# Placement of the vector engine's semaphore waits around the masked-max step in attention and the layer-norm statistics in the FFN, with small filler memsets

A Trainium2 kernel in raw Bass, reviewed for correctness before it was run.

## The reference

~~~python
import numpy as np
import jax
import jax.numpy as jnp
def _softmax(x, axis=-1):
    return jax.nn.softmax(x, axis=axis)
def _gelu(x):
    return jax.nn.gelu(x, approximate=True)
def _silu(x):
    return jax.nn.silu(x)
def _sigmoid(x):
    return jax.nn.sigmoid(x)
def _layernorm(x, axis=-1, eps=1e-05):
    m = jnp.mean(x, axis=axis, keepdims=True)
    v = jnp.var(x, axis=axis, keepdims=True)
    return (x - m) / jnp.sqrt(v + eps)
def _scatter_add(tgt, idx, src, axis=0):
    return tgt.at[idx].add(src)
def _segment_sum(src, seg, n):
    return jax.ops.segment_sum(src, seg, n)
kernel_name = 'mk_seq_postln_d1_jaxref_r8_838479'
def setup_inputs(seed: int=0):
    np.random.seed(seed)
    _w = jnp.asarray
    def _L0_attn_setup():
        import jax, jax.numpy as jnp
        import numpy as np
        HIDDEN = 512
        N_HEADS = 32
        KV_HEADS = 8
        HEAD_DIM = 128
        LOW_RANK = 64
        TOP_K_ROPE = 32
        ROPE_THETA = 10000.0
        B, S = (2, 256)
        GROUPS = N_HEADS // KV_HEADS
        _half = HEAD_DIM // 2
        _m = np.ones(_half, dtype=bool)
        _m[:TOP_K_ROPE] = False
        _m = np.concatenate([_m, _m])
        NOPE_MASK = np.tile(_m, KV_HEADS)
        ROPE_IDX = jnp.asarray(np.where(~NOPE_MASK)[0])
        NOPE_IDX = jnp.asarray(np.where(NOPE_MASK)[0])
        R_DIM = int((~NOPE_MASK).sum())
        C_DIM = LOW_RANK * KV_HEADS
        def _rope_tables(seq_len, dtype):
            inv_freq = 1.0 / ROPE_THETA ** (np.arange(0, HEAD_DIM, 2, dtype=np.float32) / HEAD_DIM)
            pos = np.arange(seq_len, dtype=np.float32)
            freqs = np.outer(pos, inv_freq)
            emb = np.concatenate([freqs, freqs], axis=-1)
            return (jnp.asarray(np.cos(emb), dtype), jnp.asarray(np.sin(emb), dtype))
        def _rotate_half(x):
            x1, x2 = (x[..., :HEAD_DIM // 2], x[..., HEAD_DIM // 2:])
            return jnp.concatenate([-x2, x1], axis=-1)
        key = jax.random.key(seed)
        ks = jax.random.split(key, 7)
        s = 0.02
        return {'hidden_states': jax.random.normal(ks[0], (B, S, HIDDEN), jnp.float32), 'Wq': jax.random.normal(ks[1], (N_HEADS * HEAD_DIM, HIDDEN), jnp.float32) * s, 'Wkr': jax.random.normal(ks[2], (R_DIM, HIDDEN), jnp.float32) * s, 'Wdk': jax.random.normal(ks[3], (C_DIM, HIDDEN), jnp.float32) * s, 'Wupk': jax.random.normal(ks[4], (KV_HEADS * HEAD_DIM - R_DIM, C_DIM), jnp.float32) * s, 'Wupv': jax.random.normal(ks[5], (KV_HEADS * HEAD_DIM, C_DIM), jnp.float32) * s, 'Wo': jax.random.normal(ks[6], (HIDDEN, N_HEADS * HEAD_DIM), jnp.float32) * s}
    _L0_attn_in = _L0_attn_setup()
    def _L0_ffn_setup():
        import jax, jax.numpy as jnp
        import numpy as np
        GROUP = 64
        def dequant_q40(w, s, out_features, in_features):
            msb = w >> 4
            lsb = (w & 15 ^ 8) - 8
            g = jnp.concatenate([msb, lsb], axis=1).reshape(-1, GROUP)
            deq = g.astype(s.dtype) * s[:, None]
            return deq.reshape(out_features, in_features)
        key = jax.random.key(seed)
        ks = jax.random.split(key, 7)
        dim, hidden = (512, 1376)
        B, S = (2, 256)
        def packed(k, din, dout):
            return jax.random.randint(k, (din * dout // GROUP // 2, GROUP), -128, 128, dtype=jnp.int32)
        def scales(k, din, dout):
            return (jax.random.uniform(k, (din * dout // GROUP,), dtype=jnp.float32) + 0.5) * 0.01
        x = jax.random.normal(ks[0], (B, S, dim), dtype=jnp.float32)
        w1 = packed(ks[1], dim, hidden)
        s1 = scales(ks[2], dim, hidden)
        w2 = packed(ks[3], hidden, dim)
        s2 = scales(ks[4], hidden, dim)
        w3 = packed(ks[5], dim, hidden)
        s3 = scales(ks[6], dim, hidden)
        return {'x': x, 'w1': w1, 's1': s1, 'w2': w2, 's2': s2, 'w3': w3, 's3': s3}
    _L0_ffn_in = _L0_ffn_setup()
    _d = {'L0_attn_hidden_states': _L0_attn_in['hidden_states'], 'L0_attn_Wq': _L0_attn_in['Wq'], 'L0_attn_Wkr': _L0_attn_in['Wkr'], 'L0_attn_Wdk': _L0_attn_in['Wdk'], 'L0_attn_Wupk': _L0_attn_in['Wupk'], 'L0_attn_Wupv': _L0_attn_in['Wupv'], 'L0_attn_Wo': _L0_attn_in['Wo'], 'L0_ffn_w1': _L0_ffn_in['w1'], 'L0_ffn_s1': _L0_ffn_in['s1'], 'L0_ffn_w2': _L0_ffn_in['w2'], 'L0_ffn_s2': _L0_ffn_in['s2'], 'L0_ffn_w3': _L0_ffn_in['w3'], 'L0_ffn_s3': _L0_ffn_in['s3']}
    _x0 = _d['L0_attn_hidden_states']
    _d['L0_attn_hidden_states'] = jax.random.normal(jax.random.fold_in(jax.random.key(seed), 1), (2, 1024, 512), dtype=_x0.dtype)
    del _x0
    return _d
def reference(L0_attn_hidden_states, L0_attn_Wq, L0_attn_Wkr, L0_attn_Wdk, L0_attn_Wupk, L0_attn_Wupv, L0_attn_Wo, L0_ffn_w1, L0_ffn_s1, L0_ffn_w2, L0_ffn_s2, L0_ffn_w3, L0_ffn_s3):
    def _L0_attn_ref(hidden_states, Wq, Wkr, Wdk, Wupk, Wupv, Wo):
        import jax, jax.numpy as jnp
        import numpy as np
        HIDDEN = 512
        N_HEADS = 32
        KV_HEADS = 8
        HEAD_DIM = 128
        LOW_RANK = 64
        TOP_K_ROPE = 32
        ROPE_THETA = 10000.0
        B, S = (2, 256)
        GROUPS = N_HEADS // KV_HEADS
        _half = HEAD_DIM // 2
        _m = np.ones(_half, dtype=bool)
        _m[:TOP_K_ROPE] = False
        _m = np.concatenate([_m, _m])
        NOPE_MASK = np.tile(_m, KV_HEADS)
        ROPE_IDX = jnp.asarray(np.where(~NOPE_MASK)[0])
        NOPE_IDX = jnp.asarray(np.where(NOPE_MASK)[0])
        R_DIM = int((~NOPE_MASK).sum())
        C_DIM = LOW_RANK * KV_HEADS
        def _rope_tables(seq_len, dtype):
            inv_freq = 1.0 / ROPE_THETA ** (np.arange(0, HEAD_DIM, 2, dtype=np.float32) / HEAD_DIM)
            pos = np.arange(seq_len, dtype=np.float32)
            freqs = np.outer(pos, inv_freq)
            emb = np.concatenate([freqs, freqs], axis=-1)
            return (jnp.asarray(np.cos(emb), dtype), jnp.asarray(np.sin(emb), dtype))
        def _rotate_half(x):
            x1, x2 = (x[..., :HEAD_DIM // 2], x[..., HEAD_DIM // 2:])
            return jnp.concatenate([-x2, x1], axis=-1)
        bsz, q_len, _ = hidden_states.shape
        dt = hidden_states.dtype
        q = (hidden_states @ Wq.T).reshape(bsz, q_len, N_HEADS, HEAD_DIM).transpose(0, 2, 1, 3)
        k_r0 = hidden_states @ Wkr.T
        key_flat = jnp.zeros((bsz, q_len, KV_HEADS * HEAD_DIM), dt).at[..., ROPE_IDX].set(k_r0)
        k = key_flat.reshape(bsz, q_len, KV_HEADS, HEAD_DIM).transpose(0, 2, 1, 3)
        cos, sin = _rope_tables(q_len, dt)
        cos, sin = (cos[None, None], sin[None, None])
        q = q * cos + _rotate_half(q) * sin
        k = k * cos + _rotate_half(k) * sin
        k_r = k.transpose(0, 2, 1, 3).reshape(bsz, q_len, KV_HEADS * HEAD_DIM)[..., ROPE_IDX]
        c_kv = hidden_states @ Wdk.T
        k_c = c_kv @ Wupk.T
        v = (c_kv @ Wupv.T).reshape(bsz, q_len, KV_HEADS, HEAD_DIM).transpose(0, 2, 1, 3)
        key_full = jnp.zeros((bsz, q_len, KV_HEADS * HEAD_DIM), dt).at[..., NOPE_IDX].set(k_c).at[..., ROPE_IDX].set(k_r)
        k = key_full.reshape(bsz, q_len, KV_HEADS, HEAD_DIM).transpose(0, 2, 1, 3)
        k = jnp.repeat(k, GROUPS, axis=1)
        v = jnp.repeat(v, GROUPS, axis=1)
        scale = 1.0 / jnp.sqrt(jnp.asarray(HEAD_DIM, dt))
        scores = jnp.einsum('bhqd,bhkd->bhqk', q, k) * scale
        causal = jnp.tril(jnp.ones((q_len, q_len), bool))
        scores = jnp.where(causal[None, None], scores, jnp.asarray(-1000000000.0, dt))
        attn = jax.nn.softmax(scores, axis=-1)
        out = jnp.einsum('bhqk,bhkd->bhqd', attn, v)
        out = out.transpose(0, 2, 1, 3).reshape(bsz, q_len, N_HEADS * HEAD_DIM)
        return out @ Wo.T
    def _L0_ffn_ref(x, w1, s1, w2, s2, w3, s3):
        import jax, jax.numpy as jnp
        import numpy as np
        GROUP = 64
        def dequant_q40(w, s, out_features, in_features):
            msb = w >> 4
            lsb = (w & 15 ^ 8) - 8
            g = jnp.concatenate([msb, lsb], axis=1).reshape(-1, GROUP)
            deq = g.astype(s.dtype) * s[:, None]
            return deq.reshape(out_features, in_features)
        dim = x.shape[-1]
        hidden = w1.shape[0] * w1.shape[1] * 2 // dim
        W1 = dequant_q40(w1, s1, hidden, dim)
        W3 = dequant_q40(w3, s3, hidden, dim)
        W2 = dequant_q40(w2, s2, dim, hidden)
        a = jnp.einsum('bsd,hd->bsh', x, W1)
        b = jnp.einsum('bsd,hd->bsh', x, W3)
        h = jax.nn.silu(a) * b
        return jnp.einsum('bsh,dh->bsd', h, W2)
    x = L0_attn_hidden_states
    x = _layernorm(x + _L0_attn_ref(x, L0_attn_Wq, L0_attn_Wkr, L0_attn_Wdk, L0_attn_Wupk, L0_attn_Wupv, L0_attn_Wo), axis=-1)
    x = _layernorm(x + _L0_ffn_ref(x, L0_ffn_w1, L0_ffn_s1, L0_ffn_w2, L0_ffn_s2, L0_ffn_w3, L0_ffn_s3), axis=-1)
    return x
_drawn_inputs = setup_inputs
def setup_inputs(seed=0):
    import zlib
    import numpy as np
    out = dict(_drawn_inputs(seed))
    spreads = {}
    factors = {'L0_attn_Wq': 8.0, 'L0_attn_Wkr': 8.0, 'L0_attn_Wupk': 8.0}
    for name, (base, spread) in spreads.items():
        noise = np.random.default_rng([zlib.crc32(name.encode()), seed]).standard_normal(out[name].shape)
        drawn = base * np.exp(spread * noise) if base else spread * noise
        out[name] = jnp.asarray(drawn.astype(out[name].dtype))
    for name, factor in factors.items():
        out[name] = (out[name] * factor).astype(out[name].dtype)
    return out
~~~

## The kernel before

This version passed the check below.

Parts that the change does not touch are left out, as marked.

~~~python
from contextlib import ExitStack
import numpy as np
import concourse.bass as bass
from concourse import mybir
F32 = mybir.dt.float32
F32R = mybir.dt.float32r
I32 = mybir.dt.int32
ALU = mybir.AluOpType
ACT = mybir.ActivationFunctionType
B, S, D = 2, 1024, 512
HEADS, KV, HD = 32, 8, 128
GQ = HEADS // KV
GROUPS = B * KV
C = 512
F = 1376
P = 128
DC = D // P
TB = 512
NBLK = B * S // TB
QT = S // P
FT = (F + P - 1) // P
HI, LO = 0, 1
PASSES = ((HI, HI), (HI, LO), (LO, HI))
SCALE = float(1.0 / np.sqrt(np.float32(HD)))
MASKED = -1.0e30
EPS = 1e-5
CELLS = QT * GQ
LAG = 3
STEPS = 40
S_RING = 4
PT_UNITS = 3
# ... lines 32 to 38 left out
PIECES = 48
def unit_of(i, j0):
    return i if i < 4 else 4 + 2 * (i - 4) + j0 // 4
UNITS = 12
UNIT_TILE = [0, 1, 2, 3, 4, 4, 5, 5, 6, 6, 7, 7]
# ... lines 44 to 64 left out
USES = use_numbers(False)[1]
# ... lines 66 to 70 left out
def program(nc, x, xT, wqT, wkrT, wdkT, wupkT, wupvT, woT, w1p, s1p, w3p, s3p, w2p, s2p, cosT, sinT, shifts, out):
    xs_d = nc.dram_tensor("xs_d", [NBLK, P, 2, DC, TB], F32).ap()
    k_d = nc.dram_tensor("k_d", [GROUPS // 4, 4, P, 2, S], F32).ap()
    v_d = nc.dram_tensor("v_d", [GROUPS, P, QT, 2, HD], F32).ap()
    y_d = nc.dram_tensor("y_d", [B, QT, P, D], F32).ap()
    x1_d = nc.dram_tensor("x1_d", [NBLK, 4, P, D], F32).ap()
    x1s_d = nc.dram_tensor("x1s_d", [NBLK, P, 2, DC, TB], F32).ap()
# ... lines 78 to 90 left out
def stage_a(nc, x, xT, wkrT, wdkT, wupkT, wupvT, cosT, sinT, xs_d, k_d, v_d, y_d):
    with ExitStack() as ctx:
        def sb(name, shape, dt):
            return ctx.enter_context(nc.sbuf_tensor(name, shape, dt))
        def sem(name):
            return ctx.enter_context(nc.semaphore(name))
# ... lines 97 to 110 left out
        RING = 5
        bank = [ctx.enter_context(nc.psum_tensor(f"a_ps{i}", [P, TB], F32)) for i in range(RING)]
# ... lines 113 to 124 left out
        WEIGHTS = [(wdkT, None, wdk), (wkrT, None, wkr), (wupkT, None, wupk), (wupvT, 0, wupv), (wupvT, 1, wupv)]
        NW = len(WEIGHTS)
        CG, RG, NG, VG, GROUPS_A = 0, 4, 8, 12, 20
# ... lines 128 to 225 left out
                for quad in range(2):
                    if quad == 1:
                        dve.wait_ge(rope_done, 4 * t + 2)
                    for k in range(2):
                        g = RG + 2 * quad + k
                        dve.wait_ge(mm, GROUPS_A * t + g + 1 + MM0)
                        nc.vector.tensor_tensor(rt[:, 2 * k], bank[g % RING][:], cos_t, ALU.mult).then_inc(rope_t, 1)
                        nc.vector.tensor_tensor(rt[:, 2 * k + 1], bank[g % RING][:], sin_t, ALU.mult).then_inc(bank_free, 1)
                    dve.wait_ge(rope_t, 4 * t + 2 * quad + 2)
                    dve.wait_ge(bank_free, GROUPS_A * t + RG + 2 * quad + 2 + FREE0)
                    for k, (a, b, op) in enumerate(((0, 3, ALU.subtract), (2, 1, ALU.add))):
                        dve.wait_ge(kr_lo, 4 * t + 2 * quad + k + 1)
                        nc.vector.tensor_tensor(kf[:, k], rt[:, a], rt[:, b], op).then_inc(rope_done, 1)
                for n in range(4):
                    dve.wait_ge(part_hi, GROUPS_A * t + NG + n + 1)
                    nc.vector.tensor_tensor(ks[:, n, LO], bank[(NG + n) % RING][:], ks[:, n, HI],
                                            ALU.subtract).then_inc(bank_free, 1)
                for n in range(8):
                    dve.wait_ge(part_hi, GROUPS_A * t + VG + n + 1)
                    nc.vector.tensor_tensor(vs[:, n % 2, :, LO, :], bank[(VG + n) % RING][:].rearrange("p (g d) -> p g d", g=4),
                                            vs[:, n % 2, :, HI, :], ALU.subtract).then_inc(bank_free, 1)
        @block.tensor
        def _(pe):
            pe.sem_inc(mm, MM0)
            def group(t, g, pairs):
                pe.wait_ge(bank_free, GROUPS_A * t + g + 1)
                three_pass(nc, bank[g % RING][:], pairs).then_inc(mm, 1)
            def project(w, m, src):
                return [(lambda p, k=k: w(p)[:, k, m * P:(m + 1) * P], lambda p, k=k: src[:, p, k]) for k in range(DC)]
            with pe.Fori(0, NBLK) as t:
                pe.wait_ge(x_lo, t + 1 + XLO0)
                pe.wait_ge(w_lo, 1)
                for m in range(4):
                    group(t, CG + m, project(weight_part(0), m, xs))
                pe.wait_ge(w_lo, 2)
                for m in range(4):
                    group(t, RG + m, project(weight_part(1), m, xs))
                pe.wait_ge(w_lo, 3)
                pe.wait_ge(bank_free, GROUPS_A * t + CG + 4 + FREE0)
                for m in range(4):
                    group(t, NG + m, project(weight_part(2), m, cs))
                pe.wait_ge(w_lo, NW)
                for n in range(8):
                    w, tt = weight_part(3 + n % 2), n // 2
                    group(t, VG + n, [(lambda p, k=k: cs[:, p, k, tt * P:(tt + 1) * P], lambda p, k=k: w(p)[:, k])
                                      for k in range(DC)])
def stage_b(nc, wqT, woT, cosT, sinT, xs_d, k_d, v_d, y_d):
    with ExitStack() as ctx:
        def sb(name, shape, dt):
            return ctx.enter_context(nc.sbuf_tensor(name, shape, dt))
        def sem(name):
            return ctx.enter_context(nc.semaphore(name))
        xs = sb("b_xs", [P, 2, DC, TB], F32R)
        kt = sb("b_kt", [P, 2, S], F32R)
        vt = sb("b_vt", [P, QT, 2, HD], F32R)
        wraw = sb("b_wraw", [P, 2, 512], F32)
        wq = sb("b_wq", [P, GQ, 2, DC, HD], F32R)
        wo = sb("b_wo", [P, GQ, 2, D], F32R)
        qs = sb("b_qs", [P, 2, GQ, 2, TB], F32R)
        sw = sb("b_sw", [P, TB], F32)
        qf = sb("b_qf", [P, TB], F32)
        cosq = sb("b_cos", [P, S], F32)
        sinq = sb("b_sin", [P, S], F32)
        mask = sb("b_mask", [P, S], F32)
        ident = sb("b_ident", [P, P], F32)
        sc = sb("b_sc", [P, S_RING, S], F32)
        nmax = sb("b_nmax", [P, S_RING], F32)
        rsum = sb("b_rsum", [P, S_RING], F32)
        rinv = sb("b_rinv", [P, S_RING], F32)
        pt = sb("b_pt", [P, PT_UNITS, 2, 4, GQ * P], F32R)
        ot = sb("b_ot", [P, 2, 2, GQ * P], F32R)
        ys = sb("b_ys", [P, 2, D], F32)
        sps = [ctx.enter_context(nc.psum_tensor(f"b_sps{i}", [P, S], F32)) for i in range(2)]
        tps = [ctx.enter_context(nc.psum_tensor(f"b_tps{i}", [P, 4, P], F32)) for i in range(2)]
        bank = [ctx.enter_context(nc.psum_tensor(f"b_ps{i}", [P, 512], F32)) for i in range(2)]
        tab_in, masked = sem("b_tab_in"), sem("b_masked")
        k_in, v_in, xs_in = sem("b_k_in"), sem("b_v_in"), sem("b_xs_in")
        w_in = [sem("b_w_in0"), sem("b_w_in1")]
        w_hi, w_lo = sem("b_w_hi"), sem("b_w_lo")
        y_in, y_out = [sem("b_y_in0"), sem("b_y_in1")], [sem("b_y_out0"), sem("b_y_out1")]
        s_done = sem("b_s_done")
        sc_done = sem("b_sc_done")
        exp_done, rinv_done, norm_done = sem("b_exp_done"), sem("b_rinv_done"), sem("b_norm_done")
        t_done = sem("b_t_done")
        pt_hi, pt_lo = sem("b_pt_hi"), sem("b_pt_lo")
        q_mm = sem("b_q_mm")
        sw_done, sin_done, add_done = sem("b_sw_done"), sem("b_sin_done"), sem("b_add_done")
        q_hi, q_lo = sem("b_q_hi"), sem("b_q_lo")
        pv_done, ot_hi, wo_done = sem("b_pv_done"), sem("b_ot_hi"), sem("b_wo_done")
        bank_free = sem("b_bank_free")
        SC0, TD0, PTLO0, PV0, WO0, ADD0, QLO0, FREE0, YO0, WL0 = 2, 8, 2, 2, 8, 1, 1, 2, 1, 2
        LAST = GROUPS - 1
        WPG = 8
        def thru(c):
            return pieces(c)[-1][0] + 1 if c >= 0 else pieces(c + CELLS)[-1][0] + 1 - PIECES
        def scores_width(i):
            w = P * (i + 1)
            return [(0, max(w, 256))] if w <= 512 else [(0, 512), (512, max(w, 768))]
        def q_number(blk, h):
            return 4 * blk + h
        FIRST_USES = GQ
        block = ctx.enter_context(nc.Block())
        @block.sync
        def _(sp):
            def load_wq(it, h, par):
                sp.wait_ge(w_lo, WPG * it + h + 1)
                sp.dma_start(wraw[:, par].rearrange("p (k m) -> p k m", k=DC), wqT[(it % KV) * GQ + h])\
                    .then_inc(w_in[par], 16)
            def load_wo(it, h, par):
                sp.wait_ge(w_lo, WPG * it + 4 + h + 1)
                sp.dma_start(wraw[:, par], woT[(it % KV) * GQ + h]).then_inc(w_in[par], 16)
            def load_k(it):
                for part in range(4):
                    sp.dma_start(words(kt[32 * part:32 * part + 32]), k_d[it // 4, part, bass.ds((it % 4) * 32, 32)])\
                        .then_inc(k_in, 16)
            def load_xs(it, blk):
                sp.dma_start(words(xs[:]), xs_d[(it // KV) * 2 + blk]).then_inc(xs_in, 16)
            def load_y(it, i):
                sp.wait_ge(y_out[i % 2], 16 * (4 * it + i // 2) + YO0)
                sp.dma_start(ys[:, i % 2], y_d[it // KV, i]).then_inc(y_in[i % 2], 16)
            def store_y(it, i, last):
                n = use_of("wo", i, last)
                sp.wait_ge(bank_free, USES * it + FIRST_USES + n + 1 + FREE0)
                sp.dma_start(y_d[it // KV, i], ys[:, i % 2]).then_inc(y_out[i % 2], 16)
            def load_v(it):
                sp.dma_start(words(vt[:]), v_d[it]).then_inc(v_in, 16)
            def load_rest(it):
                sp.wait_ge(q_mm, 8 * it + 4)
                load_xs(it, 1)
                load_wo(it, 0, 0)
                load_wo(it, 1, 1)
                load_y(it, 0)
                load_y(it, 1)
            def group(it, last):
                for step in range(STEPS):
                    if step in (1, 2):
                        load_wo(it, step + 1, (step + 1) % 2)
                    if not last:
# ... lines 364 to 368 left out
                        if step == 32:
                            sp.wait_ge(s_done, CELLS * (it + 1))
                            load_k(it + 1)
                        if step == 36:
# ... lines 373 to 444 left out
        def _(act):
# ... lines 446 to 466 left out
            def exp(it, c):
                slot, w = c % S_RING, P * (c // GQ + 1)
                act.wait_ge(sc_done, CELLS * it + c + 1 + SC0)
                nc.scalar.activation(sc[:, slot, 0:w], sc[:, slot, 0:w], ACT.Exp, bias=nmax[:, slot:slot + 1], scale=-1.0,
                                     accum_out=rsum[:, slot:slot + 1]).then_inc(exp_done, 1)
            def normalise(it, c):
                slot, w = c % S_RING, P * (c // GQ + 1)
                act.wait_ge(rinv_done, CELLS * it + c + 1)
                nc.scalar.activation(sc[:, slot, 0:w], sc[:, slot, 0:w], ACT.Copy, scale=rinv[:, slot:slot + 1])\
                    .then_inc(norm_done, 1)
            def hi_pt(it, c):
                i, h = c // GQ, c % GQ
                for n, j0, nj in pieces(c):
                    u = unit_of(i, j0)
                    act.wait_ge(t_done, PIECES * it + n + 1 + TD0)
                    if h == 0:
                        tile = UNIT_TILE[(u - PT_UNITS) % UNITS] - (QT if u < PT_UNITS else 0)
                        act.wait_ge(pv_done, QT * it + tile + 1 + PV0)
                    nc.scalar.activation(pt[:, u % PT_UNITS, HI, 0:nj, h * P:(h + 1) * P], tps[n % 2][:, 0:nj], ACT.Copy)\
                        .then_inc(pt_hi, 1)
            def hi_ot(it, i, bk):
                act.wait_ge(pv_done, QT * it + i + 1 + PV0)
                act.wait_ge(wo_done, QT * it + i - 1 + WO0)
                nc.scalar.activation(ot[:, i % 2, HI], bank[bk][:], ACT.Copy).then_inc(ot_hi, 1)
            def group(it, last):
                for step in range(STEPS):
                    if 0 <= step - LAG - 1 < CELLS:
                        hi_pt(it, step - LAG - 1)
                    if step < CELLS:
                        exp(it, step)
                    if step < GQ:
                        hi_wo(it, step, step % 2)
                    if 0 <= step - 1 < CELLS:
                        normalise(it, step - 1)
                    if not last and 13 <= step < 17:
                        hi_wq(it + 1, step - 13, (step - 13) % 2, 8 * it + 4 + step - 13 + 1)
                    for _n, kind, a, h in acts(step - 2, last):
                        if kind == "q":
                            hi_q(it, a if a else 2, h)
                    for n, kind, a, h in acts(step - 1, last):
                        if kind == "q":
                            swap_q(it, a if a else 2, h, n % 2)
                        elif kind == "pv":
                            hi_ot(it, a, n % 2)
            for h in range(GQ):
                hi_wq(0, h, h % 2, None)
            for h in range(GQ):
                swap_q(0, 0, h, h % 2)
                hi_q(0, 0, h)
            group(0, False)
            with act.Fori(1, LAST) as it:
                group(it, False)
            group(LAST, True)
        @block.vector
        def _(dve):
            dve.sem_inc(sc_done, SC0)
            dve.sem_inc(pt_lo, PTLO0)
            dve.sem_inc(bank_free, FREE0)
            dve.sem_inc(add_done, ADD0)
            dve.wait_ge(tab_in, 32)
            dve.wait_ge(masked, 4)
            def cos_q(it, blk, h, bk):
                n = 8 * it + q_number(blk, h)
                dve.wait_ge(sw_done, 2 * (n + 1))
                dve.wait_ge(q_lo, n + 1)
                nc.vector.tensor_tensor(qf[:], bank[bk][:], cosq[:, blk % 2 * TB:blk % 2 * TB + TB], ALU.mult)\
                    .then_inc(bank_free, 1)
            def add_q(it, blk, h, use):
                dve.wait_ge(sin_done, 8 * it + q_number(blk, h) + 1)
                dve.wait_ge(bank_free, use + 1 + FREE0)
                nc.vector.tensor_tensor(qf[:], qf[:], sw[:], ALU.add).then_inc(add_done, 1)
            def mask_max(it, c):
                i, slot = c // GQ, c % S_RING
                w = P * (i + 1)
                dve.wait_ge(s_done, CELLS * it + c + 1)
                dve.wait_ge(t_done, PIECES * it + thru(c - S_RING) + TD0)
                nc.vector.tensor_tensor_reduce(out=sc[:, slot, 0:w], in0=sps[c % 2][:, 0:w], in1=mask[:, S - w:S],
                                               scale=-SCALE, scalar=3.0e38, op0=ALU.add, op1=ALU.min,
                                               accum_out=nmax[:, slot:slot + 1]).then_inc(sc_done, 1)
            def reciprocal(it, c):
                slot = c % S_RING
                dve.wait_ge(exp_done, CELLS * it + c + 1)
                nc.vector.reciprocal(rinv[:, slot:slot + 1], rsum[:, slot:slot + 1]).then_inc(rinv_done, 1)
            def lo_pt(it, c):
                i, h = c // GQ, c % GQ
                for n, j0, nj in pieces(c):
                    u = unit_of(i, j0) % PT_UNITS
                    dve.wait_ge(pt_hi, PIECES * it + n + 1)
                    nc.vector.tensor_tensor(pt[:, u, LO, 0:nj, h * P:(h + 1) * P], tps[n % 2][:, 0:nj],
                                            pt[:, u, HI, 0:nj, h * P:(h + 1) * P], ALU.subtract).then_inc(pt_lo, 1)
            def lo_ot(it, i, bk):
                dve.wait_ge(ot_hi, QT * it + i + 1)
                nc.vector.tensor_tensor(ot[:, i % 2, LO], bank[bk][:], ot[:, i % 2, HI], ALU.subtract)\
                    .then_inc(bank_free, 1)
            def add_y(it, i, bk):
                dve.wait_ge(wo_done, QT * it + i + 1 + WO0)
                dve.wait_ge(y_in[i % 2], 16 * (4 * it + i // 2 + 1))
                nc.vector.tensor_tensor(ys[:, i % 2], bank[bk][:], ys[:, i % 2], ALU.add).then_inc(bank_free, 1)
            def group(it, last):
                base = USES * it + FIRST_USES
                for step in range(STEPS):
                    if 0 <= step - LAG - 1 < CELLS:
                        lo_pt(it, step - LAG - 1)
                    if step < CELLS:
                        mask_max(it, step)
                    if 0 <= step - 1 < CELLS:
                        reciprocal(it, step - 1)
                    for n, kind, a, h in acts(step - 2, last):
                        if kind == "q":
                            add_q(it, a if a else 2, h, base + n)
                    for n, kind, a, h in acts(step - 1, last):
                        if kind == "q":
                            cos_q(it, a if a else 2, h, n % 2)
                        elif kind == "pv":
                            lo_ot(it, a, n % 2)
                        else:
                            add_y(it, a, n % 2)
            for h in range(GQ):
                cos_q(0, 0, h, h % 2)
                add_q(0, 0, h, h)
            group(0, False)
            with dve.Fori(1, LAST) as it:
                group(it, False)
            group(LAST, True)
        @block.tensor
        def _(pe):
            pe.sem_inc(t_done, TD0)
            pe.sem_inc(pv_done, PV0)
            pe.sem_inc(wo_done, WO0)
            pe.wait_ge(masked, 4)
            def scores(it, c):
                i, h = c // GQ, c % GQ
                if c == 0:
                    pe.wait_ge(k_in, 64 * (it + 1))
                pe.wait_ge(q_lo, 8 * it + q_number(i // 4, h) + 1 + QLO0)
                pe.wait_ge(sc_done, CELLS * it + c + 1)
                q = (i % 4) * P
                for a, b in scores_width(i):
                    last = three_pass(nc, sps[c % 2][:, a:b], [(lambda p: qs[:, i // 4, h, p, q:q + P], lambda p: kt[:, p, a:b])])
                last.then_inc(s_done, 1)
            def transposes(it, c):
                pe.wait_ge(norm_done, CELLS * it + c + 1)
                for n, j0, nj in pieces(c):
                    pe.wait_ge(pt_lo, PIECES * it + n + 1)
                    for j in range(nj):
                        last = nc.tensor.transpose(tps[n % 2][:, j], sc[:, c % S_RING, (j0 + j) * P:(j0 + j + 1) * P], ident[:])
                    last.then_inc(t_done, 1)
            def take_bank(use):
                pe.wait_ge(bank_free, use + 1)
            def queries(it, blk, h, n, use, weights, blocks):
                pe.wait_ge(xs_in, 16 * blocks)
                pe.wait_ge(w_lo, weights + WL0)
                take_bank(use)
                three_pass(nc, bank[n % 2][:], [(lambda p, k=k: wq[:, h, p, k], lambda p, k=k: xs[:, p, k]) for k in range(DC)])\
                    .then_inc(q_mm, 1)
            def values(it, i, n, use):
                if i == 0:
                    pe.wait_ge(v_in, 16 * (it + 1))
                pe.wait_ge(pt_lo, PIECES * it + thru(GQ * i + GQ - 1) + PTLO0)
                take_bank(use)
                three_pass(nc, bank[n % 2][:],
                           [(lambda p, j=j: vt[:, j, p], lambda p, j=j: pt[:, unit_of(i, j) % PT_UNITS, p, j % 4])
                            for j in range(i + 1)]).then_inc(pv_done, 1)
            def project(it, i, n, use, pv_use):
                if i == 0:
                    pe.wait_ge(w_lo, WPG * (it + 1) + WL0)
                pe.wait_ge(bank_free, pv_use + 1 + FREE0)
                take_bank(use)
                three_pass(nc, bank[n % 2][:], [(lambda p, h=h: ot[:, i % 2, p, h * P:(h + 1) * P], lambda p, h=h: wo[:, h, p])
                                                for h in range(GQ)]).then_inc(wo_done, 1)
            def group(it, last):
                base = USES * it + FIRST_USES
                for step in range(STEPS):
                    if step < CELLS:
                        scores(it, step)
                    for n, kind, a, h in acts(step, last):
                        if kind == "q" and a == 1:
                            queries(it, 1, h, n, base + n, WPG * it + 4, 2 * it + 2)
                        elif kind == "q":
                            queries(it + 1, 0, h, n, base + n, WPG * (it + 1) + h + 1, 2 * it + 3)
                        elif kind == "pv":
                            values(it, a, n, base + n)
                        else:
                            project(it, a, n, base + n, base + use_of("pv", a, last))
                    if 0 <= step - LAG < CELLS:
                        transposes(it, step - LAG)
            for h in range(GQ):
# ... lines 654 to 657 left out
            group(LAST, True)
def rstd_steps(nc, dve, chain, var, sd, rs, tmp, sqrt_asked, sqrt_done, asked, done):
    def link(ins):
        chain[0] = chain[0] + 1
# ... lines 662 to 666 left out
    link(nc.vector.reciprocal(rs, sd))
    link(nc.vector.tensor_tensor(tmp, rs, rs, ALU.mult))
    link(nc.vector.tensor_tensor(tmp, tmp, var, ALU.mult))
    link(nc.vector.tensor_scalar(tmp, tmp, -0.5, 1.5, ALU.mult, ALU.add))
    link(nc.vector.tensor_tensor(rs, rs, tmp, ALU.mult))
def stage_c(nc, y_d, x1_d, x1s_d):
    NT = B * QT
    with ExitStack() as ctx:
        def sb(name, shape, dt):
            return ctx.enter_context(nc.sbuf_tensor(name, shape, dt))
        def sem(name):
            return ctx.enter_context(nc.semaphore(name))
        y = sb("c_y", [P, NT, D], F32)
        stats = sb("c_stats", [P, NT, 6], F32)
        mv = sb("c_mv", [P, NT, 2], F32)
        var, sd, rs, tmp = (sb(f"c_{n}", [P, NT], F32) for n in ("var", "sd", "rs", "tmp"))
        ident = sb("c_ident", [P, P], F32)
        xs = sb("c_xs", [P, 2, 2, DC, TB], F32R)
        tps = [ctx.enter_context(nc.psum_tensor(f"c_tps{i}", [P, DC, P], F32)) for i in range(4)]
        y_in = [sem(f"c_y_in{b}") for b in range(NBLK)]
        ids, st, ag = sem("c_ids"), sem("c_st"), sem("c_ag")
        link = sem("c_link")
        sqrt_asked, sqrt_done = sem("c_sqrt_asked"), sem("c_sqrt_done")
        norm, t_done, t_hi, t_lo = sem("c_norm"), sem("c_t_done"), sem("c_t_hi"), sem("c_t_lo")
        x1_out = sem("c_x1_out")
        xs_out = [sem("c_xs_out0"), sem("c_xs_out1")]
# ... lines 693 to 713 left out
        def _(dve):
            for n in range(NT):
                dve.wait_ge(y_in[n // 4], 16)
                nc.vector.bn_stats(stats[:, n], y[:, n]).then_inc(st, 1)
            for n in range(NT):
                dve.wait_ge(st, n + 1)
                nc.vector.bn_aggr(mv[:, n], stats[:, n]).then_inc(ag, 1)
            dve.wait_ge(ag, NT)
            nc.vector.tensor_copy(var[:], mv[:, :, 1]).then_inc(ag, 1)
            dve.wait_ge(ag, NT + 1)
            rstd_steps(nc, dve, [0, link], var[:], sd[:], rs[:], tmp[:], sqrt_asked, sqrt_done, 1, 1)
            for n in range(NT + 1):
                if n < NT:
# ... lines 727 to 735 left out
        def _(act):
            act.wait_ge(sqrt_asked, 1)
            nc.scalar.activation(sd[:], var[:], ACT.Sqrt).then_inc(sqrt_done, 1)
            for n in range(NT):
                act.wait_ge(t_done, n + 1)
                if n % 4 == 0 and n >= 8:
                    act.wait_ge(xs_out[n // 4 % 2], 16)
# ... lines 743 to 745 left out
        def _(pe):
            pe.wait_ge(ids, 2)
            for n in range(NT):
# ... lines 749 to 751 left out
                for k in range(DC):
                    last = nc.tensor.transpose(tps[n % 4][:, k], y[:, n, k * P:(k + 1) * P], ident[:])
                last.then_inc(t_done, 1)
def stage_d(nc, w1p, s1p, w3p, s3p, w2p, s2p, shifts, x1_d, x1s_d, out):
    with ExitStack() as ctx:
        def sb(name, shape, dt):
            return ctx.enter_context(nc.sbuf_tensor(name, shape, dt))
        def sem(name):
            return ctx.enter_context(nc.semaphore(name))
# ... lines 761 to 771 left out
        mv = sb("d_mv", [P, 4, 2], F32)
        var, sd, rs, tmp = (sb(f"d_{n}", [P, 4], F32) for n in ("var", "sd", "rs", "tmp"))
        aps = [ctx.enter_context(nc.psum_tensor(f"d_a{i}", [P, TB], F32)) for i in range(2)]
        bps = [ctx.enter_context(nc.psum_tensor(f"d_b{i}", [P, TB], F32)) for i in range(2)]
        yps = [ctx.enter_context(nc.psum_tensor(f"d_y{i}", [P, D], F32)) for i in range(4)]
# ... lines 777 to 782 left out
        h_hi, h_lo, h_used = sem("d_h_hi"), sem("d_h_lo"), sem("d_h_used")
        z_done, st, rlink = sem("d_z_done"), sem("d_st"), sem("d_rlink")
        sqrt_asked, sqrt_done, o_ready = sem("d_sqrt_asked"), sem("d_sqrt_done"), sem("d_o_ready")
        AB0, HLO0, HU0, Z0, O0 = 2, 2, 2, 1, 1
        LOADS = 2 * 2 + 2 * 2 + 1 + 4
# ... lines 788 to 843 left out
                    nc.scalar.activation(hi, src, ACT.Copy).then_inc(w_hi, 1)
            def hidden(n, f, first):
                k, w = FT * n + f, width(f)
                act.wait_ge(a_done, k + 1)
                act.wait_ge(h_lo, k + 1)
                nc.scalar.activation(hb[0:w, f % 2], aps[f % 2][0:w], ACT.Exp, scale=-1.0).then_inc(exp_done, 1)
                if first and f + 2 < FT:
                    weights_hi(f + 2)
                act.wait_ge(ab_free, k + 1 + AB0)
                act.wait_ge(h_used, k + 1)
                nc.scalar.activation(hs[0:w, f % 2, HI], hb[0:w, f % 2], ACT.Copy).then_inc(h_hi, 1)
            def block_of(n, first):
                for f in range(FT):
                    hidden(n, f, first)
                act.wait_ge(sqrt_asked, n + 1)
                nc.scalar.activation(sd[:], var[:], ACT.Sqrt).then_inc(sqrt_done, 1)
            weights_hi(0)
            weights_hi(1)
            block_of(0, True)
            with act.Fori(1, NBLK) as n:
                block_of(n, False)
        @block.vector
        def _(dve):
            dve.sem_inc(ab_free, AB0)
            dve.sem_inc(h_lo, HLO0)
            dve.sem_inc(z_done, Z0)
            dve.wait_ge(sh_in, 16)
            def unpack(f):
                n, b = width(f), f % 2
                dve.wait_ge(pk_in[b], 16 * ((LOADS * (f // 2)) + LOADS - (4 - n // 32)))
                for m in range(2):
                    v = pk[:, b, m, 0:DC * n]
                    nc.vector.tensor_scalar(v, v, sh[:, 0, 0:1], sh[:, 0, 1:2], ALU.logical_shift_left,
                                            ALU.arith_shift_right).then_inc(shifted, 1)
                for c in range(4):
                    v = pk[0:n, b, 2, c * P:(c + 1) * P]
                    nc.vector.tensor_scalar(v, v, sh[0:n, 1 + c, 0:1], sh[0:n, 1 + c, 1:2], ALU.logical_shift_left,
                                            ALU.arith_shift_right).then_inc(shifted, 1)
                for m, (rows, cols) in enumerate(((P, DC * n), (P, DC * n), (n, D))):
                    dve.wait_ge(shifted, 6 * f + (1, 2, 6)[m])
                    v = sl[0:rows, b, m, 0:cols]
                    nc.vector.tensor_tensor(v, pk[0:rows, b, m, 0:cols], v, ALU.mult).then_inc(unpacked, 1)
            def hidden(n, f, first):
                k, w = FT * n + f, width(f)
                v = hb[0:w, f % 2]
                dve.wait_ge(exp_done, k + 1)
                nc.vector.tensor_scalar(v, v, 1.0, None, ALU.add).then_inc(link, 1)
                dve.wait_ge(link, 3 * k + 1)
                nc.vector.reciprocal(v, v).then_inc(link, 1)
                dve.wait_ge(link, 3 * k + 2)
                nc.vector.tensor_tensor(v, aps[f % 2][0:w], v, ALU.mult).then_inc(link, 1)
                dve.wait_ge(link, 3 * k + 3)
                dve.wait_ge(b_done, k + 1)
                nc.vector.tensor_tensor(v, bps[f % 2][0:w], v, ALU.mult).then_inc(ab_free, 1)
                if first and f + 2 < FT:
                    unpack(f + 2)
                dve.wait_ge(h_hi, k + 1)
                nc.vector.tensor_tensor(hs[0:w, f % 2, LO], v, hs[0:w, f % 2, HI], ALU.subtract).then_inc(h_lo, 1)
            def finish(n):
                dve.wait_ge(x1_in, 16 * n + 16)
                dve.wait_ge(h_used, FT * (n + 1) + HU0)
                for t in range(4):
                    nc.vector.tensor_tensor(x1[:, t], yps[t][:], x1[:, t], ALU.add).then_inc(z_done, 1)
                for t in range(4):
                    dve.wait_ge(z_done, 4 * n + t + 1 + Z0)
                    nc.vector.bn_stats(stats[:, t], x1[:, t]).then_inc(st, 1)
                for t in range(4):
                    dve.wait_ge(st, 9 * n + t + 1)
                    nc.vector.bn_aggr(mv[:, t], stats[:, t]).then_inc(st, 1)
                dve.wait_ge(st, 9 * n + 8)
                nc.vector.tensor_copy(var[:], mv[:, :, 1]).then_inc(st, 1)
                dve.wait_ge(st, 9 * n + 9)
                rstd_steps(nc, dve, [5 * n, rlink], var[:], sd[:], rs[:], tmp[:], sqrt_asked, sqrt_done, n + 1, n + 1)
                for t in range(4):
                    nc.vector.tensor_scalar(x1[:, t], x1[:, t], mv[:, t, 0:1], rs[:, t:t + 1], ALU.subtract, ALU.mult)\
                        .then_inc(o_ready, 1)
            unpack(0)
            unpack(1)
            for f in range(FT):
                hidden(0, f, True)
            finish(0)
            with dve.Fori(1, NBLK) as n:
                for f in range(FT):
                    hidden(n, f, False)
                finish(n)
        @block.tensor
        def _(pe):
            pe.sem_inc(h_used, HU0)
            def up(n, f):
                w = width(f)
                cols = slice(f * P, f * P + w)
                pe.wait_ge(ab_free, FT * n + f + 1)
                for m, (ps, wt, done) in enumerate(((aps, w1, a_done), (bps, w3, b_done))):
                    pe.wait_ge(w_lo, 3 * f + m + 1)
                    three_pass(nc, ps[f % 2][0:w], [(lambda p, k=k: wt[:, p, k, cols], lambda p, k=k: xs[:, n % 2, p, k])
                                                    for k in range(DC)]).then_inc(done, 1)
            def down(n, f):
                w = width(f)
                pe.wait_ge(w_lo, 3 * f + 3)
                pe.wait_ge(h_lo, FT * n + f + 1 + HLO0)
                if f == 0:
                    pe.wait_ge(z_done, 4 * n + Z0)
                for t in range(4):
                    for k, (a, b) in enumerate(PASSES):
                        last = nc.tensor.matmul(yps[t][:], hs[0:w, f % 2, a, t * P:(t + 1) * P], w2[0:w, b, f],
                                                start=(f == 0 and k == 0), stop=(f == FT - 1 and k == 2))
                last.then_inc(h_used, 1)
            with pe.Fori(0, NBLK) as n:
                pe.wait_ge(xs_in, 16 * n + 16)
                for f in range(FT + 1):
                    if f < FT:
                        up(n, f)
                    if f >= 1:
                        down(n, f - 1)
def kernel(L0_attn_hidden_states, L0_attn_Wq, L0_attn_Wkr, L0_attn_Wdk, L0_attn_Wupk, L0_attn_Wupv, L0_attn_Wo,
           L0_ffn_w1, L0_ffn_s1, L0_ffn_w2, L0_ffn_s2, L0_ffn_w3, L0_ffn_s3):
    import concourse.bacc as bacc
    from concourse.bass_utils import run_bass_kernel_spmd
    x = np.asarray(L0_attn_hidden_states)
    def chunked(wT, n):
        return wT.reshape(DC, P, n).transpose(1, 0, 2)
    def quads(w):
        w = np.asarray(w).reshape(2, 4, 2, 32, D).transpose(0, 2, 1, 3, 4).reshape(512, D)
        return chunked(w.T, 512)
    def packed_up(w):
        return np.asarray(w).reshape(F, 4, 64).transpose(2, 1, 0)
    def scales_up(s):
        return np.asarray(s).reshape(F, 4, 2).transpose(2, 1, 0)
    d = np.arange(D).reshape(P, 4).T.reshape(-1)
    flat = F * d[None, :] + np.arange(F)[:, None]
    w2p = np.asarray(L0_ffn_w2)[flat // P, flat % 64]
    s2p = np.asarray(L0_ffn_s2)[(F * d[None, :] + 32 * np.arange(F // 32)[:, None]) // 64]
    inv_freq = 1.0 / 10000.0 ** (np.arange(0, HD, 2, dtype=np.float32) / HD)
    emb = np.outer(np.arange(S, dtype=np.float32), inv_freq)
# ... lines 978 to 1003 left out
    for name, a in arrays.items():
        a = np.ascontiguousarray(a)
        feeds[f"in_{name}"] = a
        args.append(nc.dram_tensor(f"in_{name}", a.shape, mybir.dt.from_np(a.dtype), kind="ExternalInput").ap())
    args.append(nc.dram_tensor("out", (NBLK, 4, P, D), F32, kind="ExternalOutput").ap())
# ... lines 1009 to 1012 left out
~~~

## The change

The vector engine should no longer meet a semaphore wait directly in front of `tensor_tensor_reduce` in stage B or `bn_aggr` in stage D. In stage B the waits for the scores and the score slot move into `scores_there`, ahead of `lo_pt`. In the first four steps of a group, where no `lo_pt` runs, a one-column memset of a new tensor `spare` takes its place. In stage D one wait covers all four `bn_stats`, and a memset of `tmp` stands between it and the four `bn_aggr`. The arithmetic is meant to stay the same.

~~~diff
--- before.py
+++ after.py
@@ -288,8 +288,9 @@
         sinq = sb("b_sin", [P, S], F32)
         mask = sb("b_mask", [P, S], F32)
         ident = sb("b_ident", [P, P], F32)
         sc = sb("b_sc", [P, S_RING, S], F32)
+        spare = sb("b_spare", [P, 1], F32)
         nmax = sb("b_nmax", [P, S_RING], F32)
         rsum = sb("b_rsum", [P, S_RING], F32)
         rinv = sb("b_rinv", [P, S_RING], F32)
         pt = sb("b_pt", [P, PT_UNITS, 2, 4, GQ * P], F32R)
@@ -534,13 +535,14 @@
             def add_q(it, blk, h, use):
                 dve.wait_ge(sin_done, 8 * it + q_number(blk, h) + 1)
                 dve.wait_ge(bank_free, use + 1 + FREE0)
                 nc.vector.tensor_tensor(qf[:], qf[:], sw[:], ALU.add).then_inc(add_done, 1)
+            def scores_there(it, c):
+                dve.wait_ge(s_done, CELLS * it + c + 1)
+                dve.wait_ge(t_done, PIECES * it + thru(c - S_RING) + TD0)
             def mask_max(it, c):
                 i, slot = c // GQ, c % S_RING
                 w = P * (i + 1)
-                dve.wait_ge(s_done, CELLS * it + c + 1)
-                dve.wait_ge(t_done, PIECES * it + thru(c - S_RING) + TD0)
                 nc.vector.tensor_tensor_reduce(out=sc[:, slot, 0:w], in0=sps[c % 2][:, 0:w], in1=mask[:, S - w:S],
                                                scale=-SCALE, scalar=3.0e38, op0=ALU.add, op1=ALU.min,
                                                accum_out=nmax[:, slot:slot + 1]).then_inc(sc_done, 1)
             def reciprocal(it, c):
@@ -564,10 +566,14 @@
                 nc.vector.tensor_tensor(ys[:, i % 2], bank[bk][:], ys[:, i % 2], ALU.add).then_inc(bank_free, 1)
             def group(it, last):
                 base = USES * it + FIRST_USES
                 for step in range(STEPS):
+                    if step < CELLS:
+                        scores_there(it, step)
                     if 0 <= step - LAG - 1 < CELLS:
                         lo_pt(it, step - LAG - 1)
+                    elif step < CELLS:
+                        nc.vector.memset(spare[:], 0.0)
                     if step < CELLS:
                         mask_max(it, step)
                     if 0 <= step - 1 < CELLS:
                         reciprocal(it, step - 1)
@@ -906,10 +912,11 @@
                     nc.vector.tensor_tensor(x1[:, t], yps[t][:], x1[:, t], ALU.add).then_inc(z_done, 1)
                 for t in range(4):
                     dve.wait_ge(z_done, 4 * n + t + 1 + Z0)
                     nc.vector.bn_stats(stats[:, t], x1[:, t]).then_inc(st, 1)
+                dve.wait_ge(st, 9 * n + 4)
+                nc.vector.memset(tmp[:], 0.0)
                 for t in range(4):
-                    dve.wait_ge(st, 9 * n + t + 1)
                     nc.vector.bn_aggr(mv[:, t], stats[:, t]).then_inc(st, 1)
                 dve.wait_ge(st, 9 * n + 8)
                 nc.vector.tensor_copy(var[:], mv[:, :, 1]).then_inc(st, 1)
                 dve.wait_ge(st, 9 * n + 9)
~~~

## The check

The check is the build for the chip, then a run in the instruction-level simulator with its race detector on. The run must end, and the outputs must be finite and agree with the reference within bounds. The ways it can end:

A. it passes
B. a data race: two accesses to the same memory (SBUF, PSUM or DRAM) that nothing orders, a PSUM bank conflict among them
C. a semaphore race: a wait that different increments can meet, or an increment or clear that is not ordered with a wait and can change what the wait sees
D. deadlock or hang: instructions wait on each other for ever, whether the build finds the cycle, the simulator stops, or the run times out
E. NaN or inf turns up in an output or on the way
F. wrong values: finite, but they differ from the reference by more than the check allows
G. a read of memory that was never written or still holds another tile's data, or an access out of bounds
H. the build refuses the kernel: no space, an operand or instruction that the hardware rules do not allow, or a check of the builder such as low-precision accumulation
I. the chip stops the program with an error

## The review, before the run

**Deadlock from the earlier wait (stage B).** Vector step s now waits for `s_done` of cell s and `t_done` through cell s-4 before `lo_pt(s-4)`. This hangs only if `scores(s)`, or anything TensorE runs before it, needs `lo_pt(s-4)`.
- TensorE runs `transposes(s-4)` in step s-1. Piece n waits for `pt_lo >= PIECES * it + n + 1`, and `PTLO0` is 2, so it needs piece n-2 finished.
- A cell has at most two pieces (16·1 + 16·2 = 48). Its last piece therefore needs at most cell s-5, finished in vector step s-1.
- `values(i)` needs `lo_pt(4i+3)`, which is vector step 4i+7. `transposes(4i+3)` runs after the acts of TensorE step 4i+6, so in the old version that act could not come before step 4i+7.
- In step 4i+7, `scores` comes before the acts, so `scores_there(4i+7)` can be met first.
- `scores(s)` needs `mask_max(s-2)`, through `SC0` = 2, and `q_lo`. The query chain already sat behind `mask_max`'s wait on the same scores.
- `take_bank` depends on vector work after `mask_max`, as before.
- ScalarE's `hi_pt(s-4)` precedes `exp(s)` and needs `t_done` and, for h = 0, an earlier `pv_done`. It does not need this step's `lo_pt`.

No cycle was found. The schedule inside `acts` is not shown, but only `lo_pt` changed sides of the wait.

**Protection of `mask_max`.** Both waits still precede it in the vector stream, with only `lo_pt` or a memset between. The score banks and the `sc` slot are as well guarded as before. For c = 0 the slot wait is 48·it + (42 - 48) + 8, as in the old code.

**Step ranges.** Steps 0–3 take the memset, steps 4–31 take `lo_pt` and `mask_max`, and steps 32–35 take `lo_pt` alone. Later steps take neither. No increment was added or lost, so `sc_done` and `pt_lo` counts hold for every trip.

**`spare`.** Nothing reads it, so neither NaN nor a wrong value can come from it. The same column is written in steps 0, 1, 2 and 3 with no `then_inc`. Step 1's `s_done` does not depend on vector step 0: `scores(1)` needs `sc_done >= 32·it + 2`, which `SC0` and earlier groups supply. The first of these write-after-write pairs rests only on VectorE's program order.

The Trainium skill's "VectorE: DVE Perf Modes" page reports stale same-engine reads after writes. No stale read can occur here, because the pairs are writes of the same zero. A detector that demands a semaphore even for same-engine writes would object. Stage A's `dve.wait_ge(rope_done, 4 * t + 2)` before rewriting `rt` shows the kernel elsewhere orders same-engine reuse explicitly. This is the place that deserves the least trust.

**`tmp` in stage D.** Its last reader is the final `link` of the previous block, which appears to be waited on inside `rstd_steps`, since `rs` is used straight afterwards. The next write, `rs * rs`, follows waits on `st` at 9n+8 and 9n+9, whose increments come from instructions issued after the memset. ScalarE touches only `var` and `sd`. The ordering is sound if VectorE finishes in order.

**`st` counts.** Four `bn_stats`, four `bn_aggr` and one copy make 9 per block. `9 * n + 4` covers all four `stats` columns, a stronger condition than the old first three waits and equal to the fourth. `mv` reuse is unchanged.

**Space and rules.** The stage B tensors sum to about 197,200 bytes per partition, against roughly 208 KiB usable. `spare` adds one fp32 column, and fp32 alignment is kept. An fp32 memset into SBUF on VectorE is ordinary.

**Numerics.** No operand of a live computation changed.

The hoisted waits and the counts close. The remaining doubt is the detector's view of repeated vector-engine writes to `spare` and `tmp`, which in-order execution makes harmless.

Chances: A 0.63, B 0.26, C 0.02, D 0.04, E 0.01, F 0.01, G 0.01, H 0.01, I 0.01.

Forecast: A.

## The result

The version failed with a data race.

~~~text
RaceCondition: Single-core race (core 0)
WRITE(b_spare) without proper synchronization with prior op WRITE(b_spare) which is DVE instruction #125, but this WRITE is only synchronized with DVE instructions through #123.
Prior Instruction I-2796 : DVE Memset wait:S[b_t_done]>=2 out=[dt.float32@b_spare_set:[[1, 128], [1, 1]]] mode=Const constant=0 
Current Instruction I-2800 : DVE Memset wait:S[b_t_done]>=4 out=[dt.float32@b_spare_set:[[1, 128], [1, 1]]] mode=Const constant=0 
~~~

## The repair

A later version passed the same check. Against the failing version:

~~~diff
--- before.py
+++ after.py
@@ -283,19 +283,19 @@
         wo = sb("b_wo", [P, GQ, 2, D], F32R)
         qs = sb("b_qs", [P, 2, GQ, 2, TB], F32R)
         sw = sb("b_sw", [P, TB], F32)
         qf = sb("b_qf", [P, TB], F32)
         cosq = sb("b_cos", [P, S], F32)
         sinq = sb("b_sin", [P, S], F32)
         mask = sb("b_mask", [P, S], F32)
         ident = sb("b_ident", [P, P], F32)
         sc = sb("b_sc", [P, S_RING, S], F32)
-        spare = sb("b_spare", [P, 1], F32)
+        spare = sb("b_spare", [P, LAG + 1], F32)
         nmax = sb("b_nmax", [P, S_RING], F32)
         rsum = sb("b_rsum", [P, S_RING], F32)
         rinv = sb("b_rinv", [P, S_RING], F32)
         pt = sb("b_pt", [P, PT_UNITS, 2, 4, GQ * P], F32R)
         ot = sb("b_ot", [P, 2, 2, GQ * P], F32R)
         ys = sb("b_ys", [P, 2, D], F32)
         sps = [ctx.enter_context(nc.psum_tensor(f"b_sps{i}", [P, S], F32)) for i in range(2)]
         tps = [ctx.enter_context(nc.psum_tensor(f"b_tps{i}", [P, 4, P], F32)) for i in range(2)]
         bank = [ctx.enter_context(nc.psum_tensor(f"b_ps{i}", [P, 512], F32)) for i in range(2)]
@@ -566,19 +566,19 @@
                 nc.vector.tensor_tensor(ys[:, i % 2], bank[bk][:], ys[:, i % 2], ALU.add).then_inc(bank_free, 1)
             def group(it, last):
                 base = USES * it + FIRST_USES
                 for step in range(STEPS):
                     if step < CELLS:
                         scores_there(it, step)
                     if 0 <= step - LAG - 1 < CELLS:
                         lo_pt(it, step - LAG - 1)
                     elif step < CELLS:
-                        nc.vector.memset(spare[:], 0.0)
+                        nc.vector.memset(spare[:, step:step + 1], 0.0)
                     if step < CELLS:
                         mask_max(it, step)
                     if 0 <= step - 1 < CELLS:
                         reciprocal(it, step - 1)
                     for n, kind, a, h in acts(step - 2, last):
                         if kind == "q":
                             add_q(it, a if a else 2, h, base + n)
                     for n, kind, a, h in acts(step - 1, last):
                         if kind == "q":
~~~

## Which parts matter

Each of these was run through the same check:

- only the part of the repair at lines 292 to 292 (from `spare = sb("b_spare", [P, 1], F32)`) of the failing version: failed with a data race, as before
- only the part of the repair at lines 575 to 575 (from `nc.vector.memset(spare[:], 0.0)`) of the failing version: was refused by the build ("IndexError: slice (Some(1), Some(2), None) for dimension 1 is out of range [0, 1] for [128, 1] /   line 79, in program: stage_b(nc, wqT, woT, cosT, sinT, xs_d, k_d, v_d, y_d) /   line 521, in stage_b: @block.vector")

## Why

**The fault.** The new line `nc.vector.memset(spare[:], 0.0)` runs in steps 0 to 3 of every group. Each time it writes the one column of `spare = sb("b_spare", [P, 1], F32)`. It carries no `then_inc`, and no wait stands for step 0's memset before step 1's. VectorE therefore writes the same bytes repeatedly, with only its program order between the writes of steps 0 and 1.

**Which two writes the message names.** `scores_there` waits for `PIECES * it + thru(c - S_RING) + TD0`, and `TD0` is 8. The definition of `pieces` is left out. One piece per cell up to cell 15 and two per cell after that adds up to `PIECES = 48`.
- For it = 0, c = 0, `thru(-4)` uses cell 28, whose last piece is 41. That gives 42 - 48 = -6 and a wait for 2.
- For c = 1, cell 29 ends at piece 43. That gives -4 and a wait for 4.

The message prints `wait:S[b_t_done]>=2` on the prior memset and `wait:S[b_t_done]>=4` on the current one. They are steps 0 and 1 of the unrolled `group(0, False)`.

**Why nothing orders them.** Step 1 first waits for `s_done >= 2`. TensorE's `scores(0, 1)` needs `sc_done >= 2`, and `dve.sem_inc(sc_done, SC0)` has already supplied 2 at the start. So that wait proves nothing about `mask_max(0, 0)` or the memset before it. The wait `t_done >= 4` is met by the preset of 8. In step 0 only `mask_max` follows the memset, apart from what the unseen `acts` may add, and its increment is not waited for before step 1's memset.

The checker accordingly finds the second write "only synchronized with DVE instructions through #123", short of #125. This would fit #123 being the last `cos_q` of the prologue, which the last `add_q` waits for through `bank_free`. How instructions are numbered is not shown, so that is a likely reading only.

**The other neighbours.** By the same count, step 2 is ordered behind `mask_max(0, 0)` but not behind step 1's memset. Its `s_done >= 3` needs `sc_done >= 3`, and step 1's memset comes after `mask_max(0, 0)`. The message names one pair only and says nothing of this one.

**The repair.** `spare` gets `LAG + 1` = 4 columns, and step s writes only column s. Steps 0 to 3 no longer overlap. A column is next written one group later. There `s_done >= CELLS * (it + 1) + 1` needs `sc_done` to reach the same number, so `mask_max` of the previous group's cell 30 must have finished, long after its memsets.

Both edits are needed. Widening alone still wrote all of `spare[:]` in each step and failed as before. Indexing alone ran past the single column and the build refused it.

The repair adds no ordering. It removes the overlap, which is a real cure for the reported pair.

**What is not involved.** The moved waits, the `elif` itself and the stage D change stay in the passing version. The memset of `tmp` is followed by the waits on `st` at `9 * n + 8` and `9 * n + 9`, whose increments come from later vector instructions.

**Not settled.** Whether one shared column with a semaphore on each memset would also pass was not run.

## On a chip

Only the checker objects, as far as the code shows: nothing reads `spare` and every write stores 0.0, so neither the order of two such writes nor their overlap can change a result. The Trainium skill's "VectorE: DVE Perf Modes" page measures stale same-engine reads after writes when no semaphore intervenes, but nothing reads `spare`.

## The review in hindsight

The review found the cause and chose another letter. It named the memsets of `spare` in steps 0 to 3, showed that `SC0` and earlier groups already supply the `sc_done` count that `scores(1)` waits for, and called this the place that deserves the least trust. Its slot wait for c = 0 even gives the 2 printed in the message.

The step that went wrong is the close: "The remaining doubt is the detector's view of repeated vector-engine writes to `spare` and `tmp`, which in-order execution makes harmless." That answers whether data goes wrong, not whether two accesses lack an ordering, which is what the check asks. The forecast of A rested on program order on one engine counting as an ordering, although the review had noted that a detector might object.

The kernel shows the opposite habit. After its first in-place write of `v`, stage D's `hidden` puts `dve.wait_ge(link, 3 * k + 1)` and the `link` waits after it before each further rewrite. Stage A waits for `rope_done` before its second quad rewrites `rt`, a line the review quoted.

Putting `tmp` beside `spare` also blurred the case. The write that follows the memset of `tmp` is covered by waits on `st`, while the writes of `spare` in steps 0 and 1 had nothing.

## What to carry to other kernels

Count a filler or scratch write as an access like any other: for each pair of vector-engine writes to the same bytes, find the wait or the explicit drain that proves the first has finished. This checker did not accept VectorE's program order as an ordering, even where the value is never read. A wait that a semaphore's preset count already meets does not prove that any work has finished, so work the first trips out with numbers. Where scratch contents do not matter, a separate column per use avoids the pair, provided the reuse of each column is ordered.
